# A change to a kernel

A Trainium2 kernel in raw Bass. Each change is traced through the code before it is run; then its result is given, and at the end why.

## The inputs

From the reference program:

~~~python
kernel_name = 'mk_cond_resid_d2_seqx_r4_1a746b'
_drawn_inputs = setup_inputs
def setup_inputs(seed: int=0):
    np.random.seed(seed)
    _w = jnp.asarray
    def _rec_inputs():
        import jax
        import jax.numpy as jnp
        _rk = jax.random.key(seed)
        x = -7.109e-05 + 0.9999 * jax.random.normal(jax.random.fold_in(_rk, 1), (32, 64, 512), jnp.float32)
        _lenS = 64 - jax.random.randint(jax.random.fold_in(_rk, 7), (32,), 0, max(1, 64 // 4) + 1, jnp.int32)
        _lenS2 = 64 - jax.random.randint(jax.random.fold_in(_rk, 8), (32,), 0, max(1, 64 // 4) + 1, jnp.int32)
        itok_B_1_198 = jax.random.randint(jax.random.fold_in(_rk, 11), (32,), 1, 199, jnp.int32)
        itok_B_0_6 = jax.random.randint(jax.random.fold_in(_rk, 12), (32,), 0, 7, jnp.int32)
        return (x, itok_B_1_198, itok_B_0_6)
    x, itok_B_1_198, itok_B_0_6 = _rec_inputs()
    def _L0_cond_setup():
        import jax, jax.numpy as jnp
        import numpy as np
        B, C, T = (128, 64, 512)
        S, D = (200, 64)
        key = jax.random.key(seed)
        k1, k2, k3 = jax.random.split(key, 3)
        x = jax.random.normal(k1, (B, C, T), dtype=jnp.float32)
        conditions = jax.random.randint(k2, (B,), 0, S, dtype=jnp.int64)
        weights = jax.random.normal(k3, (S, C, D), dtype=jnp.float32) / jnp.sqrt(jnp.float32(C))
        return {'x': x, 'conditions': conditions, 'weights': weights}
    _L0_cond_all = _L0_cond_setup()
    _L0_cond_in = {k: v for k, v in _L0_cond_all.items() if k in ('weights',)}
    del _L0_cond_all
    def _L1_cond_setup():
        import jax, jax.numpy as jnp
        import numpy as np
        B, T, D_IN, D_OUT = (16, 512, 512, 512)
        N_ADAPTERS, RANK = (8, 16)
        key = jax.random.key(seed)
        k_x, k_w, k_a, k_b, k_s, k_idx = jax.random.split(key, 6)
        x = jax.random.normal(k_x, (B, T, D_IN), dtype=jnp.float32)
        W = jax.random.normal(k_w, (D_OUT, D_IN), dtype=jnp.float32) * (1.0 / np.sqrt(D_IN))
        A = jax.random.normal(k_a, (N_ADAPTERS, RANK, D_IN), dtype=jnp.float32) * 0.02
        Bm = jax.random.normal(k_b, (N_ADAPTERS, D_OUT, RANK), dtype=jnp.float32) * 0.02
        scalings = jnp.ones((N_ADAPTERS,), dtype=jnp.float32)
        adapter_idx = jax.random.randint(k_idx, (B,), 0, N_ADAPTERS, dtype=jnp.int32)
        return {'x': x, 'W': W, 'A': A, 'Bm': Bm, 'scalings': scalings, 'adapter_idx': adapter_idx}
    _L1_cond_all = _L1_cond_setup()
    _L1_cond_in = {k: v for k, v in _L1_cond_all.items() if k in ('W', 'A', 'Bm', 'scalings')}
    del _L1_cond_all
    return {'x': x, 'itok_B_1_198': itok_B_1_198, 'itok_B_0_6': itok_B_0_6, 'L0_cond_weights': _L0_cond_in['weights'], 'L1_cond_W': _L1_cond_in['W'], 'L1_cond_A': _L1_cond_in['A'], 'L1_cond_Bm': _L1_cond_in['Bm'], 'L1_cond_scalings': _L1_cond_in['scalings']}
def setup_inputs(seed=0):
    import zlib
    import numpy as np
    out = dict(_drawn_inputs(seed))
    spreads = {'L1_cond_scalings': (1.0, 0.2)}
    factors = {}
    for name, (base, spread) in spreads.items():
        noise = np.random.default_rng([zlib.crc32(name.encode()), seed]).standard_normal(out[name].shape)
        drawn = base * np.exp(spread * noise) if base else spread * noise
        out[name] = jnp.asarray(drawn.astype(out[name].dtype))
    for name, factor in factors.items():
        out[name] = (out[name] * factor).astype(out[name].dtype)
    return out
~~~

## The kernel

This version passes the check below. Lines that stand in the diff are not repeated here, as marked.

~~~python
from contextlib import ExitStack
import concourse.bass as bass
from concourse import mybir
def adapted_residual_kernel(nc, xt, indices, w0, w_t, a_t, b_t, scales, out):
    fp32 = mybir.dt.float32
    fp32r = mybir.dt.float32r
    int32 = mybir.dt.int32
    ALU = mybir.AluOpType
    ACT = mybir.ActivationFunctionType
    ds = bass.ds
    TILES, P, WIDTH = xt.shape
    C = w0.shape[1]
    PER = P // C
    K = WIDTH // P
    ADAPTERS, RANK, OUT = b_t.shape
    AC = PER * RANK
    ROW = AC + OUT + AC
    HALF = (OUT + AC) // 2
    BANK = 512
    GROUPS = 4
    XBUFS = 3
# ... lines 22 to 27 stand in the diff
    A_AT = BANK - HALF
    Z_PARTS = (((BANK - HALF, 0, HALF), (0, HALF, OUT - HALF)),
               ((BANK - HALF + AC, 0, HALF - AC), (0, HALF - AC, HALF)))
# ... lines 31 to 36 stand in the diff
    with ctx:
        def sb(name, shape, dt):
            return ctx.enter_context(nc.sbuf_tensor(name, shape, dt))
        def ps(name, shape):
            return ctx.enter_context(nc.psum_tensor(name, shape, fp32))
        def sem(name):
# ... lines 43 to 54 stand in the diff
        a_table = sb("a_table", [P, ADAPTERS, 2, K * RANK], fp32r)
        b_raw = sb("b_raw", [P, BBUFS, OUT], fp32)
        b_high = sb("b_high", [P, 2, OUT], fp32r)
        b_stack = sb("b_stack", [P, 2, OUT], fp32r)
        x_raw = sb("x_raw", [P, TILES, WIDTH], fp32)
        x_high = sb("x_high", [P, XBUFS, WIDTH], fp32r)
        x_low = sb("x_low", [P, XBUFS, WIDTH], fp32r)
# ... lines 62 to 86 stand in the diff
        w_diag = sem("w_diag")
        w_high_ready = sem("w_high_ready")
        w_low_ready = sem("w_low_ready")
# ... lines 90 to 131 stand in the diff
                                   w0[ds(which[s], 1), :, :].rearrange("a c d -> (a c) d"),
                                   ).then_inc(w0_loaded[BATCH_OF[t]], 16)
            def store(t):
                sync.wait_ge(out_ready, t + 1)
                sync.dma_start(out[PER * t:PER * (t + 1), :, :].rearrange("s c l -> (s c) l"),
                               out_sb[:, t, :]).then_inc(stored, 16)
            sync.dma_start(index_sb[:], indices.rearrange("(a i) n -> a i n", a=1)).then_inc(index_loaded, 16)
# ... lines 139 to 155 stand in the diff
                load_x(t)
                load_w0(which[t % READ], t)
                if t >= AHEAD:
                    store(t - AHEAD)
            for t in range(TILES - AHEAD, TILES - 1):
                store(t)
            last = TILES - 1
            sync.wait_ge(last_ready, 1)
            sync.dma_start(out[PER * last:, :, OUT // 2:].rearrange("s c l -> (s c) l"),
                           out_sb[:, last, OUT // 2:]).then_inc(stored, 16)
        @block.gpsimd
        def _(pool):
            nc.gpsimd.memset(ident[:], 0.0).then_inc(ident_step, 1)
# ... lines 169 to 182 stand in the diff
                    nc.gpsimd.tensor_copy(dst, src.bitcast(fp32)).then_inc(a_cols_ready, 1)
            def load_b(which, t):
                if t >= BBUFS:
                    pool.wait_ge(b_stack_ready, t - BBUFS + 1)
                for s in range(PER):
                    pool.dma_start(b_raw[s * C:(s + 1) * C, t % BBUFS, :],
                                   b_t[ds(which[s], 1), :, :].to_broadcast([GROUPS, RANK, OUT]),
                                   ).then_inc(b_loaded[t % BBUFS], 16)
            def add_identity(i):
                first, end = BATCHES[i]
                pool.wait_ge(w0_loaded[i], 16 * PER * (end - first))
                every = ident[:].rearrange("p (a q) -> p a q", a=1).to_broadcast([P, end - first, P])
                nc.gpsimd.tensor_tensor(out=w0_sb[:, first:end, :], in0=w0_sb[:, first:end, :], in1=every,
# ... lines 196 to 212 stand in the diff
                take_a(which[t % READ], t)
                if t % 2:
# ... lines 215 to 239 stand in the diff
                    act.wait_ge(b_stack_ready, t - 1)
                nc.scalar.activation(b_high[:, t % 2, :], b_raw[:, t % BBUFS, :], ACT.Copy,
# ... lines 242 to 254 stand in the diff
            high_of_w(0)
            high_of_w(1)
            high_of_w(2)
# ... lines 258 to 282 stand in the diff
            act.wait_ge(out_ready, TILES)
            act.dma_start(out[PER * last:, :, 0:OUT // 2].rearrange("s c l -> (s c) l"),
                          out_sb[:, last, 0:OUT // 2]).then_inc(stored, 16)
            act.wait_ge(stored, 16 * (TILES + 1))
        @block.vector
        def _(dve):
            nc.vector.memset(w0_sb[:], 0.0).then_inc(w0_cleared, 1)
            nc.vector.memset(warm[:], 0.0).then_inc(warm_ready, 1)
            nc.vector.memset(own_rank[:], 0.0).then_inc(own_rank_ready, 1)
# ... lines 292 to 317 stand in the diff
                dve.wait_ge(w0_added, i + 1)
                nc.vector.tensor_copy(w0_high[:, first:end, :], w0_sb[:, first:end, :]).then_inc(w0_high_ready, 1)
                dve.wait_ge(w0_high_ready, i + 1)
# ... lines 321 to 358 stand in the diff
            every = scale_sb[:].rearrange("p (a q) -> p a q", q=1).to_broadcast([P, ADAPTERS, K * RANK])
            nc.vector.tensor_tensor(out=a_scaled[:], in0=a_raw[:], in1=every, op=ALU.mult).then_inc(a_scaled_ready, 1)
            low_of_w(2)
            low_of_w(3)
            dve.wait_ge(a_high_ready, 1)
# ... lines 364 to 466 stand in the diff
    from concourse import mybir as mb
    from concourse.bass_utils import run_bass_kernel_spmd
    n_adapters, rank, d_in = L1_cond_A.shape
    samples, c, _ = x.shape
    P = 128
    K = d_in // P
    per = P // c
    arrays = {
        "xt": np.asarray(x).reshape(samples // per, P, K, P).transpose(0, 3, 2, 1).reshape(samples // per, P, d_in),
        "indices": np.stack([np.asarray(itok_B_1_198), np.asarray(itok_B_0_6)]),
        "w0": np.asarray(L0_cond_weights),
        "w_t": np.asarray(L1_cond_W).T,
        "a_t": np.asarray(L1_cond_A).reshape(n_adapters, rank, K, P).transpose(3, 0, 2, 1).reshape(P, n_adapters, K * rank),
        "b_t": np.asarray(L1_cond_Bm).transpose(0, 2, 1),
        "scales": np.asarray(L1_cond_scalings),
    }
    arrays = {name: np.ascontiguousarray(a) for name, a in arrays.items()}
    out_shape = np.asarray(x).shape
    nc = bacc.Bacc("TRN2", target_bir_lowering=False, num_devices=1)
    args = [nc.dram_tensor(name, a.shape, mb.dt.from_np(a.dtype), kind="ExternalInput").ap()
            for name, a in arrays.items()]
    args.append(nc.dram_tensor("out", out_shape, mb.dt.float32, kind="ExternalOutput").ap())
    adapted_residual_kernel(nc, *args)
    result = run_bass_kernel_spmd(nc, [arrays], core_ids=[0])
    return result.results[0]["out"]
~~~

## The check

Each version is built for the chip and then run in the instruction-level simulator with its race detector on. The run must end, and the outputs must be finite and agree with the reference within bounds. A version can fail by a data race, a semaphore race, a deadlock, NaN or inf, wrong values, a read of memory that it has not written, or a refusal by the build. The simulator fills memory that was never written with NaN and refuses most reads of bytes that still belong to an earlier tile.

## Change 1, to the kernel above

~~~diff
--- before.py
+++ after.py
@@ -22,6 +22,7 @@
     BBUFS = 4
     WARM_UP = 9
     READ = 2
+    PLAIN = 2
     AHEAD = 6
     FIRST = (AC, 0)
     A_BANK = (1, 0)
@@ -31,6 +32,9 @@
     BANK_AT = (BANK - HALF, 0)
     HH, HL, LH = 0, 1, 2
     PRODUCTS = [(n, k) for n in (HH, LH, HL) for k in range(K)]
+    PIECES = [(cols, rows) for cols in ((0, HALF), (HALF, OUT)) for rows in ((0, K // 2), (K // 2, K))]
+    DIAGONAL = ((0, 0, P, 0), (1, P, 2 * P, 0), (2, 2 * P, HALF, 1), (2, HALF, 3 * P, 3), (3, 3 * P, 4 * P, 3))
+    ADDED = (2, 3, 0, 5)
     BATCHES = ((0, 1), (1, 2)) + tuple((t, t + 2) for t in range(2, TILES, 2))
     BATCH_OF = [next(i for i, (a, b) in enumerate(BATCHES) if a <= t < b) for t in range(TILES)]
     ctx = ExitStack()
@@ -43,12 +47,12 @@
             return ctx.enter_context(nc.semaphore(name))
         index_sb = sb("index_sb", [1, 2, TILES * PER], int32)
         ident = sb("ident", [P, P], fp32)
-        ident_r = sb("ident_r", [P, P], fp32r)
-        own_rank = sb("own_rank", [P, AC], fp32)
+        own_rank = sb("own_rank", [P, PER, GROUPS, RANK], fp32)
         low_rows = sb("low_rows", [P, 1], fp32)
+        low_groups = sb("low_groups", [P, 1], fp32)
         scale_sb = sb("scale_sb", [P, ADAPTERS], fp32)
         warm = sb("warm", [1, 2], fp32)
-        w_raw = sb("w_raw", [P, K, OUT], fp32)
+        w_raw = sb("w_raw", [P, K, ROW], fp32)
         moving = sb("moving", [P, 2, K, ROW], fp32r)
         a_raw = sb("a_raw", [P, ADAPTERS, K * RANK], fp32)
         a_scaled = sb("a_scaled", [P, ADAPTERS, K * RANK], fp32)
@@ -62,25 +66,24 @@
         w0_sb = sb("w0_sb", [P, TILES, P], fp32)
         w0_high = sb("w0_high", [P, TILES, P], fp32r)
         w0_low = sb("w0_low", [P, TILES, P], fp32r)
-        low_rank = sb("low_rank", [P, AC], fp32)
-        low_rank_parts = sb("low_rank_parts", [P, PER, 2, 2, RANK], fp32r)
-        low_rank_t = sb("low_rank_t", [P, 2, P], fp32r)
+        low_rank = sb("low_rank", [P, PER, GROUPS, RANK], fp32)
+        v_high = sb("v_high", [P, 2, P], fp32r)
+        v_stack = sb("v_stack", [P, 2, P], fp32r)
         z_high = sb("z_high", [P, 2, OUT], fp32r)
         z_low = sb("z_low", [P, 2, OUT], fp32r)
         out_sb = sb("out_sb", [P, TILES, OUT], fp32)
         z_ps = [ps(f"z_ps{i}", [P, 2, BANK]) for i in range(2)]
         out_ps = [ps(f"out_ps{i}", [P, OUT]) for i in range(2)]
-        turned_ps = [ps(f"turned_ps{i}", [P, BANK]) for i in range(2)]
+        v_ps = [ps(f"v_ps{i}", [P, BANK]) for i in range(2)]
         index_loaded = sem("index_loaded")
         x_loaded = [sem(f"x_loaded{t}") for t in range(TILES)]
-        w_loaded = [sem(f"w_loaded{k}") for k in range(K)]
+        w_loaded = [sem(f"w_loaded{p}") for p in range(len(PIECES))]
         a_loaded = sem("a_loaded")
         scales_loaded = sem("scales_loaded")
         b_loaded = [sem(f"b_loaded{i}") for i in range(BBUFS)]
         w0_loaded = [sem(f"w0_loaded{i}") for i in range(len(BATCHES))]
         ident_step = sem("ident_step")
         ident_ready = sem("ident_ready")
-        ident_r_ready = sem("ident_r_ready")
         own_rank_ready = sem("own_rank_ready")
         warm_ready = sem("warm_ready")
         w0_cleared = sem("w0_cleared")
@@ -90,42 +93,50 @@
         a_scaled_ready = sem("a_scaled_ready")
         a_high_ready = sem("a_high_ready")
         a_ready = sem("a_ready")
+        raw_cols_ready = sem("raw_cols_ready")
         a_cols_ready = sem("a_cols_ready")
         b_high_ready = sem("b_high_ready")
         low_rows_ready = sem("low_rows_ready")
+        low_groups_ready = sem("low_groups_ready")
         b_stack_ready = sem("b_stack_ready")
         x_high_ready = sem("x_high_ready")
         x_low_ready = sem("x_low_ready")
         w0_added = sem("w0_added")
         w0_high_ready = sem("w0_high_ready")
         w0_low_ready = sem("w0_low_ready")
-        low_rank_done = sem("low_rank_done")
-        low_rank_masked = sem("low_rank_masked")
-        parts_high_ready = sem("parts_high_ready")
-        parts_ready = sem("parts_ready")
-        turned = sem("turned")
+        a_bank_done = sem("a_bank_done")
+        w_bank_done = sem("w_bank_done")
         low_rank_ready = sem("low_rank_ready")
-        z_done = sem("z_done")
-        z_high_ready = sem("z_high_ready")
-        z_low_ready = sem("z_low_ready")
+        v_done = sem("v_done")
+        v_high_ready = sem("v_high_ready")
+        v_ready = sem("v_ready")
+        z_high_ready = [sem("z_high_a_ready"), sem("z_high_w_ready")]
+        z_low_ready = [sem("z_low_a_ready"), sem("z_low_w_ready")]
         out_done = sem("out_done")
         out_ready = sem("out_ready")
         last_ready = sem("last_ready")
         stored = sem("stored")
+        A_PART, W_PART = 0, 1
+        bank_done = [a_bank_done, w_bank_done]
         block = ctx.enter_context(nc.Block())
         def read_indices(eng, kind, t, count, tiles):
             _, values = nc.values_load_multi_w_load_instructions(
                 index_sb[0:1, kind, PER * t:PER * (t + tiles)], engines=(eng.engine,), min_val=0, max_val=count - 1)
             return [values[PER * i:PER * (i + 1)] for i in range(tiles)]
-        def z_part(t, bank):
+        def bank_of(t, part):
+            return A_BANK[t % 2] if part == A_PART else 1 - A_BANK[t % 2]
+        def z_part(t, part):
+            bank = bank_of(t, part)
             at, col, n = Z_PARTS[t % 2][bank]
             return z_ps[t % 2][:, bank, at:at + n], col, n
         @block.sync
         def _(sync):
             def load_x(t):
                 sync.dma_start(x_raw[:, t, :], xt[t]).then_inc(x_loaded[t], 16)
-            def load_w(k):
-                sync.dma_start(w_raw[:, k, :], w_t[k * P:(k + 1) * P, :]).then_inc(w_loaded[k], 16)
+            def load_w(p):
+                (c0, c1), (k0, k1) = PIECES[p]
+                sync.dma_start(w_raw[:, k0:k1, AC + c0:AC + c1],
+                               w_t[k0 * P:k1 * P, c0:c1].rearrange("(k p) n -> p k n", p=P)).then_inc(w_loaded[p], 16)
             def load_w0(which, t):
                 for s in range(PER):
                     sync.dma_start(w0_sb[s * C:(s + 1) * C, t, s * C:(s + 1) * C],
@@ -139,17 +150,16 @@
             load_x(0)
             load_w(2)
             load_w(3)
+            sync.dma_start(a_raw[:], a_t).then_inc(a_loaded, 16)
             sync.wait_ge(index_loaded, 16)
-            which = read_indices(sync, 0, 0, w0.shape[0], READ)
+            which = read_indices(sync, 0, 0, w0.shape[0], 2 * READ)
+            load_x(2)
             sync.wait_ge(w0_cleared, 1)
             load_w0(which[0], 0)
-            load_x(1)
             load_w0(which[1], 1)
-            load_x(2)
-            which = read_indices(sync, 0, 2, w0.shape[0], READ)
-            load_w0(which[0], 2)
-            load_w0(which[1], 3)
             load_x(3)
+            load_w0(which[2], 2)
+            load_w0(which[3], 3)
             for t in range(4, TILES):
                 if t % READ == 0:
                     which = read_indices(sync, 0, t, w0.shape[0], READ)
@@ -169,14 +179,16 @@
             pool.wait_ge(ident_step, 1)
             nc.gpsimd.affine_select(out=ident[:], in_=ident[:], compare_op=ALU.not_equal, fill=1.0,
                                     base=0, pattern=[[-1, P]], channel_multiplier=1).then_inc(ident_ready, 1)
-            def add_diagonal(k):
-                pool.wait_ge(w_loaded[k], 16)
-                diag = w_raw[:, k, k * P:(k + 1) * P]
-                nc.gpsimd.tensor_tensor(out=diag, in0=diag, in1=ident[:], op=ALU.add).then_inc(w_diag, 1)
+            def take_raw_a(which, t):
+                at = 0 if t % 2 else AC + OUT
+                for s in range(PER):
+                    dst = w_raw[:, :, at + s * RANK:at + (s + 1) * RANK]
+                    src = a_scaled[:, ds(which[s], 1), :].rearrange("p a (k r) -> p (a k) r", k=K)
+                    nc.gpsimd.tensor_copy(dst, src).then_inc(raw_cols_ready, 1)
             def take_a(which, t):
                 at = 0 if t % 2 else AC + OUT
-                if t >= 2:
-                    pool.wait_ge(low_rank_done, t - 1)
+                if t >= PLAIN + 2:
+                    pool.wait_ge(a_bank_done, t - 1)
                 for s in range(PER):
                     dst = moving[:, :, :, at + s * RANK:at + (s + 1) * RANK].rearrange("p h k r -> p (h k) r")
                     src = a_table[:, ds(which[s], 1), :, :].rearrange("p a h (k r) -> p (a h k) r", k=K)
@@ -196,17 +208,22 @@
                                         op=ALU.add).then_inc(w0_added, 1)
             pool.wait_ge(ident_ready, 1)
             pool.wait_ge(index_loaded, 16)
-            which = read_indices(pool, 1, 0, ADAPTERS, READ)
-            for k in range(K):
-                add_diagonal(k)
+            which = read_indices(pool, 1, 0, ADAPTERS, 2 * READ)
+            pool.wait_ge(w_loaded[3], 16)
             load_b(which[0], 0)
+            pool.wait_ge(a_scaled_ready, 1)
+            take_raw_a(which[0], 0)
+            take_raw_a(which[1], 1)
+            load_b(which[1], 1)
             pool.wait_ge(a_ready, 1)
-            take_a(which[0], 0)
-            load_b(which[1], 1)
+            take_a(which[2], 2)
             add_identity(0)
-            take_a(which[1], 1)
             add_identity(1)
-            for t in range(2, TILES):
+            take_a(which[3], 3)
+            add_identity(BATCH_OF[3])
+            load_b(which[2], 2)
+            load_b(which[3], 3)
+            for t in range(4, TILES):
                 if t % READ == 0:
                     which = read_indices(pool, 1, t, ADAPTERS, READ)
                 load_b(which[t % READ], t)
@@ -215,25 +232,30 @@
                     add_identity(BATCH_OF[t])
         @block.scalar
         def _(act):
-            def load_w(k):
-                act.dma_start(w_raw[:, k, :], w_t[k * P:(k + 1) * P, :]).then_inc(w_loaded[k], 16)
+            def load_w(p):
+                (c0, c1), (k0, k1) = PIECES[p]
+                act.dma_start(w_raw[:, k0:k1, AC + c0:AC + c1],
+                              w_t[k0 * P:k1 * P, c0:c1].rearrange("(k p) n -> p k n", p=P)).then_inc(w_loaded[p], 16)
             load_w(0)
             load_w(1)
-            act.dma_start(a_raw[:], a_t).then_inc(a_loaded, 16)
+            act.dma_start(x_raw[:, 1, :], xt[1]).then_inc(x_loaded[1], 16)
             act.dma_start(scale_sb[:], scales.rearrange("(a n) -> a n", a=1).to_broadcast([P, ADAPTERS]),
                           ).then_inc(scales_loaded, 16)
             act.wait_ge(warm_ready, 1)
             nc.scalar.activation(warm[0:1, 1:2], warm[0:1, 0:1], ACT.Copy)
-            def high_of_w(k):
-                act.wait_ge(w_diag, k + 1)
-                nc.scalar.activation(moving[:, 0, k, AC:AC + OUT], w_raw[:, k, :], ACT.Copy).then_inc(w_high_ready, 1)
-            def high_of_z(t):
-                for bank in range(2):
-                    z, col, n = z_part(t, bank)
-                    act.wait_ge(z_done, 2 * t + bank + 1)
-                    if bank == 0 and t >= 2:
-                        act.wait_ge(out_done, t - 1)
-                    nc.scalar.activation(z_high[:, t % 2, col:col + n], z, ACT.Copy).then_inc(z_high_ready, 1)
+            def high_of_w(p):
+                (c0, c1), (k0, k1) = PIECES[p]
+                act.wait_ge(w_loaded[p], 16)
+                if ADDED[p]:
+                    act.wait_ge(w_diag, ADDED[p])
+                nc.scalar.activation(moving[:, 0, k0:k1, AC + c0:AC + c1], w_raw[:, k0:k1, AC + c0:AC + c1],
+                                     ACT.Copy).then_inc(w_high_ready, 1)
+            def high_of_z(t, part):
+                z, col, n = z_part(t, part)
+                act.wait_ge(bank_done[part], t + 1)
+                if t >= 2:
+                    act.wait_ge(out_done, t - 1)
+                nc.scalar.activation(z_high[:, t % 2, col:col + n], z, ACT.Copy).then_inc(z_high_ready[part], 1)
             def high_of_b(t):
                 act.wait_ge(b_loaded[t % BBUFS], 16 * PER * (t // BBUFS + 1))
                 if t >= 2:
@@ -242,13 +264,15 @@
                                      scale=low_rows[:, 0:1]).then_inc(b_high_ready, 1)
             def high_of_x(t):
                 act.wait_ge(x_loaded[t], 16)
-                if t >= XBUFS:
-                    act.wait_ge(z_done, 2 * (t - XBUFS) + 1)
+                if t >= PLAIN + XBUFS:
+                    act.wait_ge(w_bank_done, t - XBUFS + 1)
                 nc.scalar.activation(x_high[:, t % XBUFS, :], x_raw[:, t, :], ACT.Copy).then_inc(x_high_ready, 1)
-            def take_turned(t):
-                act.wait_ge(turned, t + 1)
-                nc.scalar.activation(low_rank_t[:, t % 2, :], turned_ps[t % 2][:, 0:P],
-                                     ACT.Copy).then_inc(low_rank_ready, 1)
+            def high_of_v(t):
+                act.wait_ge(v_done, t + 1)
+                if t >= 2:
+                    act.wait_ge(v_ready, t - 1)
+                nc.scalar.activation(v_high[:, t % 2, :], v_ps[t % 2][:, 0:P], ACT.Copy,
+                                     scale=low_groups[:, 0:1]).then_inc(v_high_ready, 1)
             def take_out(t):
                 act.wait_ge(out_done, t + 1)
                 nc.scalar.activation(out_sb[:, t, :], out_ps[t % 2][:], ACT.Copy).then_inc(out_ready, 1)
@@ -258,25 +282,32 @@
             high_of_w(3)
             act.wait_ge(a_scaled_ready, 1)
             nc.scalar.activation(a_table[:, :, 0, :], a_scaled[:], ACT.Copy).then_inc(a_high_ready, 1)
+            high_of_x(2)
+            high_of_z(0, W_PART)
+            high_of_z(1, W_PART)
+            high_of_z(0, A_PART)
             act.wait_ge(low_rows_ready, 1 + PER)
             high_of_b(0)
-            take_turned(0)
-            high_of_x(2)
-            high_of_z(0)
+            high_of_z(1, A_PART)
+            high_of_x(3)
+            act.wait_ge(low_groups_ready, 1)
+            high_of_v(0)
             high_of_b(1)
-            take_turned(1)
-            high_of_x(3)
+            high_of_v(1)
+            last = TILES - 1
             for t in range(2, TILES):
-                high_of_z(t - 1)
-                if t == 2:
-                    take_out(0)
+                if t > 2:
+                    high_of_z(t - 1, W_PART)
                 high_of_b(t)
                 if t + 2 < TILES:
                     high_of_x(t + 2)
-                take_turned(t)
+                high_of_z(t, A_PART)
+                high_of_v(t)
+                if t == 2:
+                    take_out(0)
+                if t == last:
+                    high_of_z(last, W_PART)
                 take_out(t - 1)
-            last = TILES - 1
-            high_of_z(last)
             act.wait_ge(out_done, last + 1)
             nc.scalar.activation(out_sb[:, last, 0:OUT // 2], out_ps[last % 2][:, 0:OUT // 2],
                                  ACT.Copy).then_inc(out_ready, 1)
@@ -292,26 +323,30 @@
             nc.vector.memset(low_rows[:], 0.0).then_inc(low_rows_ready, 1)
             dve.wait_ge(own_rank_ready, 1)
             for s in range(PER):
-                nc.vector.memset(own_rank[s * C:(s + 1) * C, s * RANK:(s + 1) * RANK], 1.0).then_inc(own_rank_ready, 1)
+                nc.vector.memset(own_rank[s * C:(s + 1) * C, s, :, :], 1.0).then_inc(own_rank_ready, 1)
             dve.wait_ge(low_rows_ready, 1)
             for s in range(PER):
                 nc.vector.memset(low_rows[s * C + C // 2:(s + 1) * C, :], 1.0).then_inc(low_rows_ready, 1)
             dve.wait_ge(ident_ready, 1)
-            nc.vector.tensor_copy(ident_r[:], ident[:]).then_inc(ident_r_ready, 1)
-            def high_of_x(t):
-                dve.wait_ge(x_loaded[t], 16)
-                if t >= XBUFS:
-                    dve.wait_ge(z_done, 2 * (t - XBUFS) + 1)
-                nc.vector.tensor_copy(x_high[:, t % XBUFS, :], x_raw[:, t, :]).then_inc(x_high_ready, 1)
+            odd_groups = ident[:].rearrange("p (a q r) -> p q a r", q=2, r=RANK)[:, 1, :, :]
+            nc.vector.tensor_reduce(out=low_groups[:], in_=odd_groups, axis=mybir.AxisListType.XY,
+                                    op=ALU.add).then_inc(low_groups_ready, 1)
+            def add_diagonal(i):
+                k, c0, c1, p = DIAGONAL[i]
+                dve.wait_ge(w_loaded[p], 16)
+                diag = w_raw[:, k, AC + c0:AC + c1]
+                nc.vector.tensor_tensor(out=diag, in0=diag, in1=ident[:, c0 - k * P:c1 - k * P],
+                                        op=ALU.add).then_inc(w_diag, 1)
             def low_of_x(t):
-                dve.wait_ge(x_high_ready, t + 1)
+                dve.wait_ge(x_high_ready, t - PLAIN + 1)
                 nc.vector.tensor_tensor(out=x_low[:, t % XBUFS, :], in0=x_raw[:, t, :],
                                         in1=x_high[:, t % XBUFS, :].bitcast(fp32),
                                         op=ALU.subtract).then_inc(x_low_ready, 1)
-            def low_of_w(k):
-                dve.wait_ge(w_high_ready, k + 1)
-                nc.vector.tensor_tensor(out=moving[:, 1, k, AC:AC + OUT], in0=w_raw[:, k, :],
-                                        in1=moving[:, 0, k, AC:AC + OUT].bitcast(fp32),
+            def low_of_w(p):
+                (c0, c1), (k0, k1) = PIECES[p]
+                dve.wait_ge(w_high_ready, p + 1)
+                nc.vector.tensor_tensor(out=moving[:, 1, k0:k1, AC + c0:AC + c1], in0=w_raw[:, k0:k1, AC + c0:AC + c1],
+                                        in1=moving[:, 0, k0:k1, AC + c0:AC + c1].bitcast(fp32),
                                         op=ALU.subtract).then_inc(w_low_ready, 1)
             def split_w0(i):
                 first, end = BATCHES[i]
@@ -321,38 +356,42 @@
                 nc.vector.tensor_tensor(out=w0_low[:, first:end, :], in0=w0_sb[:, first:end, :],
                                         in1=w0_high[:, first:end, :].bitcast(fp32),
                                         op=ALU.subtract).then_inc(w0_low_ready, 1)
-            def low_of_z(t):
-                for bank in range(2):
-                    z, col, n = z_part(t, bank)
-                    dve.wait_ge(z_high_ready, 2 * t + bank + 1)
-                    if bank == 0 and t >= 2:
-                        dve.wait_ge(out_done, t - 1)
-                    nc.vector.tensor_tensor(out=z_low[:, t % 2, col:col + n], in0=z,
-                                            in1=z_high[:, t % 2, col:col + n].bitcast(fp32),
-                                            op=ALU.subtract).then_inc(z_low_ready, 1)
+            def low_of_z(t, part):
+                z, col, n = z_part(t, part)
+                dve.wait_ge(z_high_ready[part], t + 1)
+                if t >= 2:
+                    dve.wait_ge(out_done, t - 1)
+                nc.vector.tensor_tensor(out=z_low[:, t % 2, col:col + n], in0=z,
+                                        in1=z_high[:, t % 2, col:col + n].bitcast(fp32),
+                                        op=ALU.subtract).then_inc(z_low_ready[part], 1)
             def low_of_b(t):
                 dve.wait_ge(b_high_ready, t + 1)
                 if t >= 2:
-                    dve.wait_ge(z_done, 2 * (t - 1))
+                    dve.wait_ge(out_done, t - 1)
                 nc.vector.tensor_tensor(out=b_stack[:, t % 2, :], in0=b_raw[:, t % BBUFS, :],
                                         in1=b_high[:, t % 2, :].bitcast(fp32),
                                         op=ALU.subtract).then_inc(b_stack_ready, 1)
-            def split_low_rank(t):
-                dve.wait_ge(low_rank_done, t + 1)
-                nc.vector.tensor_tensor(out=low_rank[:], in0=z_ps[t % 2][:, A_BANK[t % 2], A_AT:A_AT + AC],
-                                        in1=own_rank[:], op=ALU.mult).then_inc(low_rank_masked, 1)
+            def take_low_rank(t):
+                dve.wait_ge(a_bank_done, t + 1)
                 if t:
-                    dve.wait_ge(turned, t)
-                dve.wait_ge(low_rank_masked, t + 1)
-                twice = low_rank[:].rearrange("p (s h r) -> p s h r", s=PER, h=1).to_broadcast([P, PER, 2, RANK])
-                nc.vector.tensor_copy(low_rank_parts[:, :, :, 0, :], twice).then_inc(parts_high_ready, 1)
-                dve.wait_ge(parts_high_ready, t + 1)
-                nc.vector.tensor_tensor(out=low_rank_parts[:, :, :, 1, :], in0=twice,
-                                        in1=low_rank_parts[:, :, :, 0, :].bitcast(fp32),
-                                        op=ALU.subtract).then_inc(parts_ready, 1)
-            high_of_x(0)
-            low_of_x(0)
+                    dve.wait_ge(v_done, t)
+                u = z_ps[t % 2][:, A_BANK[t % 2], A_AT:A_AT + AC]
+                each = u.rearrange("p (s g r) -> p s g r", s=PER, g=1).to_broadcast([P, PER, GROUPS, RANK])
+                nc.vector.tensor_tensor(out=low_rank[:], in0=each, in1=own_rank[:],
+                                        op=ALU.mult).then_inc(low_rank_ready, 1)
+            def low_of_v(t):
+                dve.wait_ge(v_high_ready, t + 1)
+                if t >= 2:
+                    dve.wait_ge(out_done, t - 1)
+                nc.vector.tensor_tensor(out=v_stack[:, t % 2, :], in0=v_ps[t % 2][:, 0:P],
+                                        in1=v_high[:, t % 2, :].bitcast(fp32),
+                                        op=ALU.subtract).then_inc(v_ready, 1)
+            add_diagonal(0)
+            add_diagonal(1)
+            add_diagonal(2)
             low_of_w(0)
+            add_diagonal(3)
+            add_diagonal(4)
             low_of_w(1)
             dve.wait_ge(a_loaded, 16)
             dve.wait_ge(scales_loaded, 16)
@@ -364,103 +403,132 @@
             nc.vector.tensor_tensor(out=a_table[:, :, 1, :], in0=a_scaled[:],
                                     in1=a_table[:, :, 0, :].bitcast(fp32),
                                     op=ALU.subtract).then_inc(a_ready, 1)
-            high_of_x(1)
-            low_of_x(1)
+            low_of_x(2)
+            dve.wait_ge(own_rank_ready, 1 + PER)
+            take_low_rank(0)
+            low_of_z(0, A_PART)
+            low_of_z(0, W_PART)
+            low_of_z(1, W_PART)
+            low_of_b(0)
             split_w0(0)
-            dve.wait_ge(own_rank_ready, 1 + PER)
-            split_low_rank(0)
-            low_of_b(0)
-            low_of_x(2)
+            low_of_x(3)
             split_w0(1)
-            split_low_rank(1)
-            low_of_z(0)
+            take_low_rank(1)
+            low_of_z(1, A_PART)
+            low_of_v(0)
             low_of_b(1)
-            low_of_x(3)
+            low_of_v(1)
+            last = TILES - 1
             for t in range(2, TILES):
-                low_of_z(t - 1)
-                split_low_rank(t)
+                if t > 2:
+                    low_of_z(t - 1, W_PART)
                 low_of_b(t)
+                take_low_rank(t)
+                low_of_z(t, A_PART)
                 if t + 2 < TILES:
                     low_of_x(t + 2)
+                low_of_v(t)
                 if t % 2 == 0:
                     split_w0(BATCH_OF[t])
-            last = TILES - 1
-            low_of_z(last)
+            low_of_z(last, W_PART)
             dve.wait_ge(out_ready, TILES)
             nc.vector.tensor_copy(out_sb[:, last, OUT // 2:], out_ps[last % 2][:, OUT // 2:]).then_inc(last_ready, 1)
         @block.tensor
         def _(pe):
-            def products(t, bank, which):
-                at = FIRST[t % 2] + bank * HALF
+            def z_bank(t, part):
+                bank = bank_of(t, part)
+                return z_ps[t % 2][:, bank, BANK_AT[bank]:BANK_AT[bank] + HALF]
+            def plain_products(t, part, ks):
+                at = FIRST[t % 2] + bank_of(t, part) * HALF
+                for k in ks:
+                    last = nc.tensor.matmul(z_bank(t, part), x_raw[:, t, k * P:(k + 1) * P],
+                                            w_raw[:, k, at:at + HALF], start=(k == 0), stop=(k == K - 1))
+                return last
+            def products(t, part, which):
+                at = FIRST[t % 2] + bank_of(t, part) * HALF
                 for n, k in which:
                     x = x_low if n == LH else x_high
                     if (n, k) == (HH, 0):
-                        pe.wait_ge(x_high_ready, t + 1)
+                        pe.wait_ge(x_high_ready, t - PLAIN + 1)
                     if (n, k) == (LH, 0):
-                        pe.wait_ge(x_low_ready, t + 1)
-                    if t == 0:
-                        pe.wait_ge(w_low_ready if n == HL else w_high_ready, k + 1)
-                    last = nc.tensor.matmul(z_ps[t % 2][:, bank, BANK_AT[bank]:BANK_AT[bank] + HALF],
-                                            x[:, t % XBUFS, k * P:(k + 1) * P],
+                        pe.wait_ge(x_low_ready, t - PLAIN + 1)
+                    last = nc.tensor.matmul(z_bank(t, part), x[:, t % XBUFS, k * P:(k + 1) * P],
                                             moving[:, int(n == HL), k, at:at + HALF],
                                             start=((n, k) == PRODUCTS[0]), stop=((n, k) == PRODUCTS[-1]))
                 return last
-            def low_rank_bank(t):
-                pe.wait_ge(a_cols_ready, PER * (t + 1))
-                if t >= 2:
-                    pe.wait_ge(z_low_ready, 2 * (t - 1))
-                products(t, A_BANK[t % 2], PRODUCTS).then_inc(low_rank_done, 1)
-            def turn(t):
-                if t == 0:
-                    pe.wait_ge(ident_r_ready, 1)
-                pe.wait_ge(parts_ready, t + 1)
-                if t >= 2:
-                    pe.wait_ge(low_rank_ready, t - 1)
-                nc.tensor.matmul(turned_ps[t % 2][:, 0:P], low_rank_parts[:].rearrange("p s q h r -> p (s q h r)"),
-                                 ident_r[:], start=True, stop=True).then_inc(turned, 1)
-            def delta(t):
+            def a_bank(t):
+                pe.wait_ge(a_cols_ready, PER * (t - PLAIN + 1))
+                pe.wait_ge(z_low_ready[A_PART], t - 1)
+                products(t, A_PART, PRODUCTS).then_inc(a_bank_done, 1)
+            def w_bank(t, first, end):
+                if first == 0:
+                    pe.wait_ge(z_low_ready[W_PART], t - 1)
+                last = products(t, W_PART, PRODUCTS[first:end])
+                if end == len(PRODUCTS):
+                    last.then_inc(w_bank_done, 1)
+            def weigh_low_rank(t):
                 pe.wait_ge(low_rank_ready, t + 1)
-                pe.wait_ge(b_stack_ready, t + 1)
-                for bank in range(2):
-                    z, col, n = z_part(t, bank)
-                    nc.tensor.matmul(z, low_rank_t[:, t % 2, :], b_stack[:, t % 2, col:col + n],
-                                     start=False, stop=True, skip_group_check=True).then_inc(z_done, 1)
+                pe.wait_ge(w0_added, BATCH_OF[t] + 1)
+                if t >= 2:
+                    pe.wait_ge(v_ready, t - 1)
+                nc.tensor.matmul(v_ps[t % 2][:, 0:P], low_rank[:].rearrange("p s g r -> p (s g r)"),
+                                 w0_sb[:, t, :], start=True, stop=True).then_inc(v_done, 1)
             def layer0(t):
-                pe.wait_ge(z_high_ready, 2 * (t + 1))
-                pe.wait_ge(w0_high_ready, BATCH_OF[t] + 1)
                 pe.wait_ge(w0_low_ready, BATCH_OF[t] + 1)
+                pe.wait_ge(z_high_ready[A_PART], t + 1)
+                pe.wait_ge(z_high_ready[W_PART], t + 1)
                 if t >= 2:
                     pe.wait_ge(out_ready, t - 1)
                 nc.tensor.matmul(out_ps[t % 2][:], w0_high[:, t, :], z_high[:, t % 2, :], start=True, stop=False)
                 nc.tensor.matmul(out_ps[t % 2][:], w0_low[:, t, :], z_high[:, t % 2, :], start=False, stop=False)
-                pe.wait_ge(z_low_ready, 2 * (t + 1))
+                pe.wait_ge(v_ready, t + 1)
+                pe.wait_ge(b_stack_ready, t + 1)
+                nc.tensor.matmul(out_ps[t % 2][:], v_stack[:, t % 2, :], b_stack[:, t % 2, :], start=False, stop=False)
+                pe.wait_ge(z_low_ready[A_PART], t + 1)
+                pe.wait_ge(z_low_ready[W_PART], t + 1)
                 nc.tensor.matmul(out_ps[t % 2][:], w0_high[:, t, :], z_low[:, t % 2, :],
                                  start=False, stop=True).then_inc(out_done, 1)
             pe.wait_ge(ident_ready, 1)
             for _ in range(WARM_UP):
-                nc.tensor.matmul(turned_ps[1][:, 0:P], ident[:], ident[:], start=True, stop=True)
-            products(0, 1 - A_BANK[0], PRODUCTS[0:2 * K])
-            pe.wait_ge(a_cols_ready, PER)
-            products(0, A_BANK[0], PRODUCTS).then_inc(low_rank_done, 1)
-            products(0, 1 - A_BANK[0], PRODUCTS[2 * K:])
-            pe.wait_ge(a_cols_ready, PER * 2)
-            products(1, A_BANK[1], PRODUCTS[0:K])
-            turn(0)
-            products(1, A_BANK[1], PRODUCTS[K:]).then_inc(low_rank_done, 1)
-            products(1, 1 - A_BANK[1], PRODUCTS[0:2 * K])
-            turn(1)
-            delta(0)
-            products(1, 1 - A_BANK[1], PRODUCTS[2 * K:])
-            delta(1)
+                nc.tensor.matmul(v_ps[1][:, 0:P], ident[:], ident[:], start=True, stop=True)
+            pe.wait_ge(x_loaded[0], 16)
+            pe.wait_ge(w_diag, ADDED[0])
+            plain_products(0, W_PART, range(0, K // 2))
+            pe.wait_ge(w_loaded[1], 16)
+            pe.wait_ge(w_diag, ADDED[1])
+            plain_products(0, W_PART, range(K // 2, K)).then_inc(w_bank_done, 1)
+            pe.wait_ge(x_loaded[1], 16)
+            pe.wait_ge(w_loaded[2], 16)
+            plain_products(1, W_PART, range(0, K // 2))
+            pe.wait_ge(w_diag, ADDED[3])
+            plain_products(1, W_PART, range(K // 2, K)).then_inc(w_bank_done, 1)
+            pe.wait_ge(raw_cols_ready, PER)
+            plain_products(0, A_PART, range(K)).then_inc(a_bank_done, 1)
+            pe.wait_ge(raw_cols_ready, 2 * PER)
+            plain_products(1, A_PART, range(K)).then_inc(a_bank_done, 1)
+            pe.wait_ge(w_low_ready, len(PIECES))
+            a_bank(2)
+            weigh_low_rank(0)
+            w_bank(2, 0, K)
+            weigh_low_rank(1)
             layer0(0)
-            for t in range(2, TILES):
-                low_rank_bank(t)
-                products(t, 1 - A_BANK[t % 2], PRODUCTS[0:2 * K])
-                turn(t)
+            w_bank(2, K, 2 * K)
+            weigh_low_rank(2)
+            layer0(1)
+            w_bank(2, 2 * K, 3 * K)
+            last = TILES - 1
+            for t in range(3, last):
+                a_bank(t)
+                w_bank(t, 0, 2 * K)
+                weigh_low_rank(t)
                 layer0(t - 1)
-                products(t, 1 - A_BANK[t % 2], PRODUCTS[2 * K:])
-                delta(t)
-            layer0(TILES - 1)
+                w_bank(t, 2 * K, 3 * K)
+            a_bank(last)
+            w_bank(last, 0, 2 * K)
+            weigh_low_rank(last)
+            w_bank(last, 2 * K, 3 * K)
+            layer0(last - 1)
+            layer0(last)
 def kernel(x, itok_B_1_198, itok_B_0_6, L0_cond_weights, L1_cond_W, L1_cond_A, L1_cond_Bm, L1_cond_scalings):
     import numpy as np
     import concourse.bacc as bacc
~~~

### Trace

1. The diff in order.
   - Constants PLAIN, PIECES, DIAGONAL and ADDED.
   - `own_rank` and `low_rank` grow to [P,2,4,16]. `low_groups`, `v_high`, `v_stack` and `v_ps` are new; `w_raw` widens to ROW; `ident_r` and the turned buffers go.
   - Semaphores: per-piece `w_loaded`, `a_bank_done`/`w_bank_done`, and split `z_high_ready`/`z_low_ready`.
   - Sync: load order, and eight indices at once.
   - Pool: `take_raw_a`, later `take_a`.
   - Scalar: `high_of_w`, `high_of_z(t, part)`, `high_of_v`.
   - Vector: `add_diagonal`, the `low_groups` reduce, `take_low_rank`, `low_of_v`.
   - Tensor: plain fp32 products for tiles 0 and 1, `weigh_low_rank`, a fourth term in `layer0`, and no `delta`.

2. Sizes: P=128, PER=2, K=4, AC=32, ROW=576, HALF=272, TILES=16. Pieces: p0 is cols 0..272 rows 0,1; p1 the same cols rows 2,3; p2 cols 272..512 rows 0,1; p3 those cols rows 2,3. Diagonal entries 0 and 1 lie in p0, entry 2 (row 2, cols 256..272) in p1, entries 3 and 4 in p3. ADDED=(2,3,0,5) matches. Both DMA sides are [P,2,n].

3. Does tile 0 or 1 read unwritten `w_raw`? Tile 0 W_PART is bank 0, ROW cols 32..304, W 0..272: p0 through `w_diag` 2, p1 through `w_diag` 3. Tile 1 W_PART is bank 1, cols 272..544, W 240..512: p0 and p2 for rows 0,1, then `w_diag` 5 for rows 2,3. Tile 0 A_PART is cols 304..576; cols 544..576 come from `take_raw_a(…, 0)`, awaited by `raw_cols_ready` 2. Tile 1 A_PART is cols 0..272, with 0..32 awaited at 4. Every byte has a writer and a wait.

4. Is the algebra kept? `low_rank[c,s,g,r]` is u masked to the sample's own rows. `weigh_low_rank` gives v[(s g r), d] from `w0_sb` after `w0_added`. `odd_groups` is [P,4,16], so its sum is 1 where partition//16 is odd. `v_stack` therefore holds high v on g=0,2 and low v on g=1,3. `low_rows` marks g=2,3, so `b_stack` is high on g=0,1 and low on g=2,3. The four groups make all four products, and the order of v against (s g r) matches `b_raw`. The value is the former delta passed through W0.

5. Reuse of buffers.
   - `high_of_x(5)` waits `w_bank_done` 3, so tile 2's last reader is finished.
   - `take_a(4)` waits `a_bank_done` 3, tile 2's reads of cols 544..576.
   - `high_of_v(2)` waits `v_ready` 1; `low_of_v(2)` and `low_of_b(2)` wait `out_done` 1.
   - `take_low_rank(t)` waits `v_done` t for the single `low_rank`.
   - `weigh_low_rank(2)` waits `v_ready` 1 before rewriting `v_ps[0]`.
   - `a_bank(2)` waits `z_low_ready[A_PART]` 1. On the vector engine `take_low_rank(0)` is issued before `low_of_z(0, A_PART)`, and the Trainium skill's PSUM page calls that queue strict FIFO.

6. Is there a cycle? The tensor engine at `weigh_low_rank(0)` needs `low_rank_ready` 1 and `w0_added` 1; Pool does `take_a(2)`, then `add_identity(0)`. `take_low_rank(1)` needs `v_done` 1, which that matmul gives. `weigh_low_rank(2)` needs `low_of_b(2)` past, hence `out_done` 1, and `layer0(0)` stands earlier in the queue. At t=3, `high_of_z(2, W_PART)` needs `w_bank_done` 3, posted before `a_bank(3)`. At t=15, `high_of_z(15, W_PART)` precedes `take_out(14)`; the tensor engine finishes W without needing that copy, since its last W products stand before `layer0(14)`. No cycle appears.

7. Operands: the new PSUM reads on the vector engine take one PSUM input each. Pool reads only SBUF. PSUM banks are z 4, out 2, v 2, which is 8. The A and W groups stand in separate banks, so their starts do not clear each other.

8. Which engines read the A bank once `a_bank_done` rises? Scalar: `act.wait_ge(bank_done[part], t + 1)` followed by an activation of `z`. For tile 0 this is `z_ps[0]` bank 1, cols 0..240. Vector: `dve.wait_ge(a_bank_done, t + 1)` followed by `take_low_rank`, reading `z_ps[0]` bank 1, cols 240..272. Both cover all 128 partitions.

9. Does something else order that pair? Before `take_low_rank(0)` the vector engine has `low_of_x(2)` (needing `x_high_ready` 1) and `own_rank_ready`. Scalar before `high_of_z(0, A_PART)` has the `high_of_w` copies, the `a_table` copy, `high_of_x(2)` and the W_PART copies. Neither waits for the other's access: `low_rank_ready` is awaited only by the tensor engine, and `z_high_ready[A_PART]` only by the later `low_of_z`. For tile 2, `high_of_b(2)` leads to `low_of_b(2)` and then `take_low_rank(2)`, while scalar goes on to `high_of_x(4)` and `high_of_z(2, A_PART)`; the vector side's `v_done` 2 is posted before `out_done` 1, which both await. Tile 15 has the same form. The pair is unordered for every tile.

10. Was it ordered before? The former `high_of_z` waited `z_done`, posted by `delta`, which waited `low_rank_ready`, itself behind `turn` and `parts_ready`. The vector read of u was thus complete. The removed chain carried the ordering. The code's last tile also has `dve.wait_ge(out_ready, TILES)` before the vector read of the other half of `out_ps`, which keeps two reads of one bank apart.

11. Do two reads matter? The Trainium skill's PSUM page says accesses by two different engines to one bank and quadrant collide even when both read and even at disjoint columns, and that they must be guarded by bank. Other z reads stay serial: `low_of_z` waits for `z_high_ready`, and `low_of_v` for `v_high_ready`.

12. Weighing: data flow, counts, algebra and progress hold. The one fault met is the scalar and vector read of the same A bank, released together by `a_bank_done`, first at tile 0 or 1. As a forecast, a bank conflict reported as a race is the likely failure; what remains open is whether the detector counts two reads, in which case the rest would pass.

Verdict before the run: it fails with a data race (chance of passing: 40 in 100).

### Result

The version failed with a data race.

~~~text
PsumBankConflict: PSUM bank conflict (core 0): Activation READ(z_ps0) and the earlier DVE READ(z_ps0) both use PSUM bank 1, partitions 0-31, and nothing orders them: the earlier instruction is DVE instruction #22 and engine Activation is only synchronized with DVE instructions through #17.
Prior Instruction I-1615 : DVE TensorTensor wait:S[a_bank_done]>=1 out=[dt.float32@low_rank_set:[[128, 128], [1, 128]]] in=[dt.float32@z_ps0_set+752:[[1024, 128], [16, 2], [0, 4], [1, 16]], dt.float32@own_rank_set:[[128, 128], [1, 128]]] op=AluOpType.mult  update:S[low_rank_ready]++1
Current Instruction I-1321 : ACT Activation wait:S[a_bank_done]>=1 out=[dt.float32r@z_high_set+272:[[1024, 128], [1, 240]]] in=[dt.float32@z_ps0_set+512:[[1024, 128], [1, 240]], 0, 1, 0] func=ActivationFunctionType.Copy  update:S[z_high_a_ready]++1
~~~

## Trying a fix

Steps 8 to 10 found it: the DVE read at offset 752 and the Activation read at 512 share `z_ps0` bank 1, both released by `a_bank_done` 1. Vector should await `z_high_ready[A_PART]`; the opposite wait would cycle, since `low_of_x(3)` precedes `take_low_rank(1)`, while `high_of_x(3)` follows `high_of_z(1, A_PART)`.

~~~diff
--- before.py
+++ after.py
@@ -374,4 +374,5 @@
             def take_low_rank(t):
                 dve.wait_ge(a_bank_done, t + 1)
+                dve.wait_ge(z_high_ready[A_PART], t + 1)
                 if t:
                     dve.wait_ge(v_done, t)
~~~

Every vector read of an A bank now follows the scalar read of it. The new risk is a cycle. For tiles 0 and 1 the scalar copy needs nothing from that tile's `take_low_rank`; from tile 2 it needs `out_done` t - 1, which `low_of_b(t)` already awaits and `layer0(t - 2)` posts before `weigh_low_rank(t)`. The other shared PSUM reads are ordered. A second fault hidden behind the early stop remains possible, but none was found in the counts. Chance of passing: 88 in 100.

The patched version passed the check.

The run confirms that the awaited `z_high_ready[A_PART]` removes the conflict and closes no cycle in the simulator; the patched version was not run on a chip. The patch cures the fault and undoes no line of the change. It gives up a possible overlap of the two reads, which one bank does not allow; tile 1 was ordered already. A wait for `low_rank_ready` in `high_of_z`, with `high_of_x(3)` moved ahead, is another place, not run.

## Why change 1 failed

The rule comes from the Trainium skill's PSUM page: two engines on one bank and quadrant conflict, read against read and disjoint columns included. Before the change `high_of_z` waited for `z_done`, which came from `delta`, behind `low_rank_ready`, `turned` and `parts_ready`, so the vector read was already complete.

A chip would be harmed when the reads overlap: the page measures an error and mostly wrong data. One semaphore releases both and nothing orders them, so they can overlap; no chip run shows it.

The trace in hindsight. The forecast was right. Steps 8 to 10 decided it, but two statements of step 9 are false. One is that `z_high_ready[A_PART]` is awaited "only by the later `low_of_z`": `layer0` awaits it too. That wait orders nothing here, since `layer0(t)` stands behind `weigh_low_rank(t)`, which needs `take_low_rank(t)`. The other is "The pair is unordered for every tile". At tile 1 `take_low_rank(1)` stands behind `low_of_x(3)`, whose `x_high_ready` 2 comes from `high_of_x(3)`, queued on the scalar engine after `high_of_z(1, A_PART)`, so that pair is ordered. The verdict does not change, because tile 0 and the tiles from 2 on have no such chain. The doubt in step 12, "whether the detector counts two reads", is settled: it does. The patched version keeps the whole change, the single `low_rank` of step 5 included, so the worries closed in steps 3 to 7 brought no failure in the simulator. No second fault was named, and no step rested on left-out lines.

To carry over. When a change moves a PSUM read to an earlier semaphore, list every other engine's read or write of that bank and quadrant, and check that a wait or a chain of waits still orders each pair, even for disjoint columns. If a wait is added, check that the awaited instruction does not itself queue behind something the waiting engine issues later.
